# A change to a kernel

A Trainium2 kernel in raw Bass. Each change is traced through the code before it is run; then its result is given, and at the end why.

## The inputs

From the reference program:

~~~python
kernel_name = 'mk_decoder_postln_d2_seqx_r8_0e399c'
~~~

The reference program's inputs, by name, type and shape:

~~~text
x: float32 [4, 256, 128]
ctx_1024: float32 [4, 64, 128]
fside_BxSxS2_0: float32 [4, 256, 64]
mask_BxSxS2_ff0: float32 [4, 256, 64]
L0_attn_Wq: float32 [128, 128]
L0_attn_bq: float32 [128]
L0_attn_Wk: float32 [128, 128]
L0_attn_bk: float32 [128]
L0_attn_Wv: float32 [128, 128]
L0_attn_bv: float32 [128]
L0_attn_Wo: float32 [128, 128]
L0_attn_bo: float32 [128]
L0_attn_et_gate: float32 [1, 1, 1]
L0_attn_is_gate: float32 [1, 1, 1]
L0_attn_time_bias: float32 [1, 1, 500]
L0_xattn_Wq: float32 [128, 128]
L0_xattn_bq: float32 [128]
L0_xattn_Wk: float32 [128, 128]
L0_xattn_bk: float32 [128]
L0_xattn_Wv: float32 [128, 128]
L0_xattn_bv: float32 [128]
L0_xattn_Wo: float32 [128, 128]
L0_xattn_bo: float32 [128]
L0_ffn_router_w: float32 [8, 128]
L0_ffn_w1: float32 [8, 256, 128]
L0_ffn_w2: float32 [8, 128, 256]
L1_attn_Wq: float32 [128, 256]
L1_attn_Wk: float32 [128, 256]
L1_attn_Wv: float32 [128, 128]
L1_attn_Wo: float32 [128, 128]
L1_attn_lambda_q1: float32 [8]
L1_attn_lambda_k1: float32 [8]
L1_attn_lambda_q2: float32 [8]
L1_attn_lambda_k2: float32 [8]
L1_attn_gamma: float32 [128]
L1_attn_beta: float32 [128]
L1_xattn_Wq: float32 [128, 128]
L1_xattn_Wk: float32 [128, 128]
L1_xattn_Wv: float32 [128, 128]
L1_xattn_gate: float32 [1, 16, 1, 1]
L1_xattn_ln_g: float32 [128]
L1_xattn_ln_b: float32 [128]
L1_xattn_Wp: float32 [128, 128]
L1_xattn_bp: float32 [128]
L1_ffn_sg_w: float32 [256, 128]
L1_ffn_su_w: float32 [256, 128]
L1_ffn_sd_w: float32 [128, 256]
L1_ffn_router_w: float32 [8, 128]
L1_ffn_routing_bias: float32 [8]
L1_ffn_wg: float32 [8, 256, 128]
L1_ffn_wu: float32 [8, 256, 128]
L1_ffn_wd: float32 [8, 128, 256]
~~~

## The kernel

This version passes the check below. Parts that the changes do not touch are left out, as marked.

~~~python
from contextlib import ExitStack
import concourse.bass as bass
from concourse import mybir
F32 = mybir.dt.float32
BF16 = mybir.dt.bfloat16
U32 = mybir.dt.uint32
ACT = mybir.ActivationFunctionType
ALU = mybir.AluOpType
AX = mybir.AxisListType
P = 128
B, T, D = 4, 256, 128
TC = 64
H, HD = 16, 8
QT = T // P
E, HID = 8, 256
HH = HID // P
STRIP = 32
G4 = P // STRIP
NPROD = 6
KPART = (0, 0, 1, 0, 2, 1)
QPART = (0, 1, 0, 2, 0, 1)
SROWS = NPROD * HD
MROWS = 3
SCALE = float(HD) ** -0.5
EXPERTS = {"f0": E, "f1": E + 1}
AFTER = 4
LAMBDA_INIT = 0.8 - 0.6 * 2.718281828459045 ** (-0.3 * 11)
EPS = 1e-5
TB = 500
TOP = -1.0
KINDS = ("a0", "x0", "f0", "d1", "x1", "f1")
UNITS = [(kind, b) for kind in KINDS for b in range(B)]
HEADS = {"a0": H, "x0": H, "d1": 2 * H, "x1": H}
KEYS = {"a0": T, "x0": TC, "d1": T, "x1": TC + T}
ATT = [u for u, (k, _) in enumerate(UNITS) if k[0] != "f"]
ORDER_A = {u: n for n, u in enumerate(ATT)}
def a_items(kind):
    if kind == "x0":
        return [(g, 0) for g in range(H // G4)]
    if kind == "x1":
        return [(s, qt) for s in range(H) for qt in range(QT)]
    return [(s, 0) for s in range(HEADS[kind])]
def b_items(kind, g):
    s0 = G4 * g
    if kind == "x0":
        return [("c", s0), ("c", s0 + 2)]
    if kind == "x1":
        return [("c", s0), ("c", s0 + 2)] + [("s", s0 + j) for j in range(G4)]
    return [("s", s0 + j) for j in range(G4)]
def groups(kind):
    return HEADS[kind] // G4
def turned(u):
    return QT * groups(UNITS[u][0]) // 4
AT_ONT, AT_WO, AT_XT, AT_PREP = 5, 6, 7, 8
FIRST_EXPERTS, AT_EXPERTS = 20, 8
def order():
    def expert_steps(u):
        return [("route", u, 0)] + [("ffn", u, e) for e in range(EXPERTS[UNITS[u][0]])] + [("ffn_end", u, 0)]
    def chain(us):
        queue = []
        now = [0]
        def due(until=None):
            while queue and (queue[0][0] <= now[0] or until is not None):
                step = queue.pop(0)[1]
                yield step
                if step[:2] == ("ffn_end", until):
                    return
        yield "xt", us[0], 0
        yield "prep", us[0], 0
        if UNITS[us[0]][0] == "a0":
            yield "setup_bias", 0, 0
        yield "amax", us[0], (0, 1)
        yield "mneg", us[0], 0
        yield "vprep", us[0], 0
        yield "xt", us[1], 0
        yield "prep", us[1], 0
        yield "vprep", us[1], 0
        for n, u in enumerate(us):
            kind = UNITS[u][0]
            G = groups(kind)
            more, mixed = n + 1 < len(us), kind == "a0"
            items = [(g, i) for g in range(G) for i in range(len(b_items(kind, g)))]
            N = len(items)
            also = {}
            if n:
                for k in range(turned(us[n - 1])):
                    also.setdefault(1 + k, []).append(("post", us[n - 1], k))
                if not mixed:
                    also.setdefault(AT_ONT * N // 16, []).append(("ont", us[n - 1], 0))
                    also.setdefault(AT_WO * N // 16, []).append(("wo", us[n - 1], 0))
            if n + 2 < len(us):
                also.setdefault(AT_XT * N // 16, []).append(("xt", us[n + 2], 0))
                also.setdefault(AT_PREP * N // 16, []).append(("prep", us[n + 2], 0))
            if mixed and n == 2:
                also.setdefault(N // 2, []).append(("setup_cross", 0, 0))
            late = N // AFTER
            for k, (g, i) in enumerate(items):
                yield "bexp", u, (g, i)
                if more and k >= late:
                    yield "amax", us[n + 1], (k - late, N - late)
                if i == 1 and g:
                    yield "pv", u, g - 1
                for step in also.get(k, ()):
                    if step[0] == "xt" and UNITS[step[1]][0] == "d1":
                        yield from due(step[1] - B)
                    yield step
                    if step[0] == "wo" and UNITS[step[1]][0] in ("x0", "x1"):
                        steps = expert_steps(step[1] + B)
                        queue += [(n + 1 if j < FIRST_EXPERTS else n + 1 + AT_EXPERTS / 16, st)
                                  for j, st in enumerate(steps)]
                now[0] = n + (k + 1) / (N + 1)
                yield from due()
            if more:
                yield "mneg", us[n + 1], 0
            now[0] = n + 1
            yield from due()
            yield "pv", u, G - 1
            if n + 2 < len(us):
                yield "vprep", us[n + 2], 0
        for k in range(turned(us[-1])):
            yield "post", us[-1], k
            now[0] += 1 / 16
            yield from due()
        for u in us if UNITS[us[0]][0] == "a0" else us[-1:]:
            yield "ont", u, 0
            yield "wo", u, 0
        if UNITS[us[-1]][0] == "x1":
            yield from due(us[-1] + B - 1)
            yield from expert_steps(us[-1] + B)
    for kinds in (("a0",), ("x0", "d1", "x1")):
        yield from chain([u for u, (k, _) in enumerate(UNITS) if k in kinds])
X_COUNT = {u: n + 1 for n, u in enumerate(u for step, u, _ in order() if step in ("wo", "ffn_end"))}
def part_of(u, part):
    n, m = part
    items = len(a_items(UNITS[u][0]))
    return items * n // m, items * (n + 1) // m
class Banks:
    def __init__(self, ctx, nc):
        self.full = [ctx.enter_context(nc.semaphore(f"bank{i}_full")) for i in range(8)]
        self.free = [ctx.enter_context(nc.semaphore(f"bank{i}_free")) for i in range(8)]
        self.uses = [0] * 8
        self.place = {}
        self.turn = {}
    def take(self, pe, key, pool):
        t = self.turn.get(pool, 0)
        self.turn[pool] = t + 1
        i = pool[t % len(pool)]
        n = self.uses[i]
        self.uses[i] = n + 1
        self.place[key] = (i, n)
        if n:
            pe.wait_ge(self.free[i], n)
        return i
    def await_full(self, eng, key):
        i, n = self.place[key]
        eng.wait_ge(self.full[i], n + 1)
        return i
    def await_read(self, eng, key):
        i, n = self.place[key]
        eng.wait_ge(self.free[i], n + 1)
POOL_A, POOL_B, POOL_O, POOL_M = (0, 1), (2, 3), (4, 5), (6, 7)
def decoder(nc, I, out):
    with ExitStack() as ctx:
        def sb(name, shape, dt=F32):
            return ctx.enter_context(nc.sbuf_tensor(name, shape, dt))
        def sem(name):
            return ctx.enter_context(nc.semaphore(name))
        banks = Banks(ctx, nc)
        PS = ctx.enter_context(nc.psum_tensor("PS", [P, 8, 512], F32))
        scr = nc.dram_tensor("parts_scratch", (4, 3, 2 * P, TC + T), BF16).ap()
        mix = nc.dram_tensor("mix_scratch", (H, B, T, HD), F32)
        ext_d = nc.dram_tensor("bias_scratch", (1, 512), F32)
        X = sb("X", [P, B, QT, D])
        C = sb("C", [TC, B, D])
        ctxT = sb("ctxT", [P, B, TC])
        ident = sb("ident", [P, P])
        identb = sb("identb", [P, P], BF16)
        flip = sb("flip", [P, P])
        W = {}
        for n, w in (("a0_q", D), ("a0_k", D), ("a0_v", D), ("a0_o", D), ("x0_q", D), ("x0_k", D), ("x0_v", D),
                     ("x0_o", D), ("d1_q", 2 * D), ("d1_k", 2 * D), ("d1_v", D), ("d1_o", D), ("x1_q", D),
                     ("x1_k", D), ("x1_v", D), ("x1_o", D), ("f0_r", E), ("f1_r", E)):
            W[n] = sb("w_" + n, [P, w])
        FW = sb("FW", [P, 2 * (E + 1) * HID])
        w1 = FW[:, 0:E * HID].rearrange("p (e i) -> p e i", i=HID)
        w2 = FW[:, E * HID:2 * E * HID].rearrange("p (e t d) -> p e t d", t=HH, d=D)
        wg = FW[:, 0:(E + 1) * HID].rearrange("p (e i) -> p e i", i=HID)
        wu = FW[:, (E + 1) * HID:2 * (E + 1) * HID].rearrange("p (e i) -> p e i", i=HID)
        wd = sb("wd", [P, E + 1, HH, D])
        cols = {n: sb("c_" + n, [P, 1]) for n in ("a0_q", "a0_k", "x0_q", "x0_k")}
        rows = {n: sb("r_" + n, [P, D]) for n in ("a0_v", "a0_o", "x0_v", "x0_o", "d1_g", "d1_b", "x1_g",
                                                   "x1_b", "x1_o")}
        rbias = sb("rbias", [P, E])
        gate_t = sb("gate_t", [P, H])
        gates = sb("gates", [P, 2])
        lam4 = sb("lam4", [P, 4, HD])
        lam = sb("lam", [P, 8])
        neghalf = sb("neghalf", [P, 2])
        iota8 = sb("iota8", [P, E])
        ones3 = sb("ones3", [MROWS, 512], BF16)
        PR = sb("PR", [P, 12, 512])
        win = PR[:, 0, :].rearrange("p (q t) -> p q t", t=T)
        bias_n = PR[:, 1, :]
        bias_t = PR[:, 2, :]
        fs = PR[:, 4, :].rearrange("p (b q t) -> p b q t", b=B, t=TC)
        fm = PR[:, 5, :].rearrange("p (b q t) -> p b q t", b=B, t=TC)
        fst = PR[0:TC, 10:12, :].rearrange("p x (b t) -> p (x b) t", t=T)
        hid = [sb(f"hid{i}", [P, 3 * QT * T // 2]) for i in range(2)]
        bias_np, bias_tp = (h[:, :].bitcast(BF16).rearrange("p (c t) -> p c t", c=3) for h in hid)
        sig = sb("sig", [P, 3 * B * QT * TC // 2])
        fsp = sig[:, :].bitcast(BF16).rearrange("p (b c t) -> p b c t", b=B, c=3)
        fstp = sb("fstp", [TC, B, 3, T], BF16)
        xT = sb("xT", [P, B, T])
        ctx0 = sb("ctx0", [P, B, P])
        qf = sb("qf", [P, 2 * T])
        kf = sb("kf", [P, 2 * T])
        rf = sb("rf", [P, 2 * T])
        vf = sb("vf", [P, 2 * T])
        hs = [h[:, 0:HH * T] for h in hid]
        sg = [sig[:, 0:HH * T], vf[:, :]]
        qp = sb("qp", [P, 3, 2 * T], BF16)
        kp = sb("kp", [P, 3, 2 * T], BF16)
        QS = sb("QS", [P, 2, 2 * H, T], BF16)
        KS = sb("KS", [P, 2, 2 * H * T], BF16)
        VX = sb("VX", [P, 2, 3, H, STRIP])
        v0 = sb("v0", [P, B, D])
        mx = sb("mx", [P, 2, 2 * H])
        mf = sb("mf", [2 * H, T])
        mr = sb("mr", [2 * H, T])
        mp = sb("mp", [2 * H, 3, T], BF16)
        OR = sb("OR", [P, 8, T])
        on = sb("on", [P, QT, D])
        cm = sb("cm", [P, QT, D])
        onb = sb("onb", [P, QT, D], BF16)
        tmp = sb("tmp", [P, H, HD])
        rs = sb("rs", [P, H])
        OT = sb("OT", [P, QT, P])
        y = sb("y", [P, QT, D])
        st = sb("st", [P, 6])
        mv = sb("mv", [P, QT, 2])
        ve = sb("ve", [P, QT])
        rstd = sb("rstd", [P, QT])
        acc = sb("acc", [P, QT, D])
        lg = sb("lg", [P, QT, E])
        le = sb("le", [P, QT, E])
        top = sb("top", [P, QT, 8])
        topi = sb("topi", [P, QT, 8], U32)
        topf = sb("topf", [P, QT, 8])
        gt = sb("gt", [P, QT, 8])
        gate = sb("gate", [P, B, QT, E])
        in_first = sem("in_first")
        in_a0 = sem("in_a0")
        in_cross = sem("in_cross")
        in_rest = sem("in_rest")
# ... lines 255 to 287 left out
        def kstack(u):
            kind, _ = UNITS[u]
            n = KEYS[kind]
            return ks_view[ORDER_A[u] % 2][:, 0:HEADS[kind] * n].rearrange("p (s t) -> p s t", t=n)
        AU = ORDER_A
# ... lines 293 to 300 left out
        def p_slot(u, g, i):
            return ((groups_before[u] + g) % 2) * 6 + i
        def p_count(u, g):
            return pbanks_before[u] + sum(len(b_items(UNITS[u][0], x)) for x in range(g + 1))
# ... lines 305 to 316 left out
        def ks_count(u):
            return kdmas[u]
        def last_b(u):
            g = groups(UNITS[u][0]) - 1
            return ("b", u, g, len(b_items(UNITS[u][0], g)) - 1)
        def prev(u, k=1):
            return ATT[AU[u] - k] if AU[u] >= k else None
        def sent_dmas(u):
            return sum(3 * (HEADS[UNITS[v][0]] // H) for v in ATT if v <= u)
        def last_t(u):
            return ("t", u, QT - 1, groups(UNITS[u][0]) // 4 - 1)
        block = ctx.enter_context(nc.Block())
        def weight(*names):
            return [(W[n][:, :], I["w_" + n]) for n in names]
        def column(*names):
            return [(cols[n][:, :], I["c_" + n]) for n in names]
        def row(*names):
            return [(rows[n][:, :], I["r_" + n].partition_broadcast(P)) for n in names]
# ... lines 335 to 355 left out
        def _(pe):
            def mm(o, l, r, start, stop):
                return pe.matmul(o, l, r, start=start, stop=stop, skip_group_check=True)
            pe.wait_ge(in_first, N_FIRST)
            pe.wait_ge(consts, 1)
            def setup_bias():
                pe.wait_ge(win_in, 16 * QT)
                i = banks.take(pe, "bn", POOL_M)
                for qt in range(QT):
                    last = mm(PS[:, i, qt * T:(qt + 1) * T], flip[:, :], win[:, qt, :], True, True)
                last.then_inc(banks.full[i], 1)
                i = banks.take(pe, "bt", POOL_M)
                for kt in range(QT):
                    for qt in range(QT):
                        last = mm(PS[:, i, kt * T + qt * P:kt * T + (qt + 1) * P], win[:, qt, kt * P:(kt + 1) * P],
                                  flip[:, :], True, True)
                last.then_inc(banks.full[i], 1)
# ... lines 373 to 386 left out
            def tokens(u):
                kind, b = UNITS[u]
                if kind != "a0":
                    pe.wait_ge(x_new, X_COUNT[u - B])
                i = banks.take(pe, ("xt", u), POOL_M)
                for qt in range(QT):
                    last = pe.transpose(PS[:, i, qt * P:(qt + 1) * P], X[:, b, qt, :], ident[:, :])
                last.then_inc(banks.full[i], 1)
# ... lines 395 to 464 left out
            def mneg(u):
                n = HEADS[UNITS[u][0]]
                banks.await_read(pe, ("a", u, len(a_items(UNITS[u][0])) - 1))
                i = banks.take(pe, ("m", u), POOL_M)
                for qt in range(QT):
                    last = pe.transpose(PS[0:n, i, qt * P:(qt + 1) * P], mx[:, qt, 0:n], ident[:, :])
                last.then_inc(banks.full[i], 1)
# ... lines 472 to 497 left out
            def pv(u, g):
# ... lines 499 to 504 left out
                V = VX[:, AU[u] % 2]
# ... lines 506 to 521 left out
            def post(u, k):
                kind, b = UNITS[u]
                gs = groups(kind)
                if k == 0:
                    for g in range(gs):
                        banks.await_read(pe, ("o", u, g))
                qt, half = divmod(k, gs // 4)
                i = banks.take(pe, ("t", u, qt, half), POOL_M)
                for g in range(4):
                    last = pe.transpose(PS[:, i, g * P:(g + 1) * P], OR[:, 4 * half + g, qt * P:(qt + 1) * P],
                                        ident[:, :])
                last.then_inc(banks.full[i], 1)
            def ont(u):
                kind, b = UNITS[u]
                if kind == "a0":
                    pe.wait_ge(mix_in, 16 * (u + 1))
                else:
                    pe.wait_ge(on_ready, AU[u] + 1)
                src = cm if kind == "a0" else on
                i = banks.take(pe, ("ont", u), POOL_M)
                for qt in range(QT):
                    last = pe.transpose(PS[:, i, qt * P:(qt + 1) * P], src[:, qt, :], ident[:, :])
                last.then_inc(banks.full[i], 1)
            def wo(u):
                kind, b = UNITS[u]
                banks.await_read(pe, ("ont", u))
                i = banks.take(pe, ("wo", u), POOL_M)
                for qt in range(QT):
                    last = mm(PS[:, i, qt * D:(qt + 1) * D], OT[:, qt, :], W[kind + "_o"][:, :], True, True)
                last.then_inc(banks.full[i], 1)
            def route(u):
                kind, b = UNITS[u]
                tokens(u)
                banks.await_read(pe, ("xt", u))
                x = xT[:, b, :]
                if kind == "f0":
                    pe.wait_ge(in_rest, N_REST)
                i = banks.take(pe, ("r", u), POOL_M)
                for qt in range(QT):
                    last = mm(PS[:, i, qt * E:(qt + 1) * E], x[:, qt * P:(qt + 1) * P], W[kind + "_r"][:, :], True, True)
                last.then_inc(banks.full[i], 1)
            def up(u, e):
                kind, b = UNITS[u]
                x = xT[:, b, :]
                if kind == "f1":
                    pe.wait_ge(late_in, 16 * len(late))
                for j, (name, w) in enumerate([("h", w1)] if kind == "f0" else [("g", wg), ("u", wu)]):
                    i = banks.take(pe, (name, u, e), (POOL_A, POOL_B)[j])
                    for t in range(HH):
                        last = mm(PS[:, i, t * T:(t + 1) * T], w[:, e, t * P:(t + 1) * P], x, True, True)
                    last.then_inc(banks.full[i], 1)
            def down(u, e):
                kind, b = UNITS[u]
                w = w2 if kind == "f0" else wd
                ne = e_before[u] + e
                banks.await_read(pe, ("h" if kind == "f0" else "u", u, e))
                i = banks.take(pe, ("y", u, e), POOL_O)
                for qt in range(QT):
                    for t in range(HH):
                        last = mm(PS[:, i, qt * D:(qt + 1) * D],
                                  hs[ne % 2][:, t * T + qt * P:t * T + (qt + 1) * P], w[:, e, t, :],
                                  t == 0, t == HH - 1)
                last.then_inc(banks.full[i], 1)
# ... lines 585 to 622 left out
            def setup_rest():
                act.wait_ge(in_rest, N_REST)
                act.activation(gate_t[:, :], gate_t[:, :], ACT.Tanh).then_inc(act_set, 1)
                act.wait_ge(lam_sums, 1)
                act.activation(lam[:, 2:4], lam[:, 0:2], ACT.Exp).then_inc(act_set, 1)
            def bexp(u, g, n):
                kind, b = UNITS[u]
                if n == 0 and groups_before[u] + g >= 2:
                    u2, g2 = (u, g - 2) if g >= 2 else (prev(u), groups(UNITS[prev(u)][0]) + g - 2)
                    banks.await_full(act, ("o", u2, g2))
                what, s = b_items(kind, g)[n]
                i = banks.await_full(act, ("b", u, g, n))
                pr = P if what == "s" else TC - (kind == "x1")
                act.activation(PR[0:pr, p_slot(u, g, n), :], PS[0:pr, i, :], ACT.Exp).then_inc(banks.free[i], 1)
            def pv(u, g):
                if g == 0 and prev(u) is not None:
                    banks.await_full(act, last_t(prev(u)))
                i = banks.await_full(act, ("o", u, g))
                act.copy(OR[:, g, :], PS[:, i, 0:T]).then_inc(banks.free[i], 1)
            def ont(u):
                i = banks.await_full(act, ("ont", u))
                act.copy(OT[:, :, :], PS[:, i, 0:QT * P].rearrange("p (q t) -> p q t", t=P)).then_inc(banks.free[i], 1)
            def route(u):
                kind, b = UNITS[u]
                act.wait_ge(rt_in, f_units.index(u) + 1)
                if kind == "f0":
                    act.activation(gt[:, :, 1], gt[:, :, 0], ACT.Tanh, scale=0.5).then_inc(rt_exp, 1)
                else:
                    act.activation(le[:, :, :], lg[:, :, :], ACT.Exp, scale=-1.0).then_inc(rt_exp, 1)
# ... lines 652 to 664 left out
            def mneg(u):
                n = HEADS[UNITS[u][0]]
                act.wait_ge(mp_ready, AU[u] + 1)
                if AU[u] < 2:
                    act.wait_ge(zeroed, 1)
                    act.wait_ge(cleared, 3)
                for p in range(MROWS):
                    act.dma_start(QS[SROWS + p:SROWS + p + 1, AU[u] % 2, 0:n, :], mp[0:n, p, :]).then_inc(m_in, 16)
# ... lines 673 to 693 left out
            def link(ins):
                nlink[0] += 1
                ins.then_inc(p_chain, 1)
                pool.wait_ge(p_chain, nlink[0])
# ... lines 698 to 709 left out
            def parts(u, src, dst, w, ready, done, sent):
                n = AU[u]
                pool.wait_ge(ready, n + 1)
                if n:
                    pool.wait_ge(sent, 16 * sent_dmas(prev(u)))
                x = src[:, 0:w]
                link(pool.tensor_copy(dst[:, 0, 0:w], x))
                link(pool.tensor_tensor(rf[:, 0:w], x, dst[:, 0, 0:w], ALU.subtract))
                link(pool.tensor_copy(dst[:, 1, 0:w], rf[:, 0:w]))
                pool.tensor_tensor(dst[:, 2, 0:w], rf[:, 0:w], dst[:, 1, 0:w], ALU.subtract).then_inc(done, 1)
                pool.wait_ge(done, n + 1)
            npow = [0]
            def power():
                npow[0] += 1
                pool.wait_ge(var_ready, npow[0])
                pool.tensor_tensor(rstd[:, :], ve[:, :], neghalf[:, :], ALU.pow).then_inc(rstd_ready, 1)
# ... lines 726 to 755 left out
            def send(u, par, parts_sb, ready, out_sem, which, in_sem, tiles):
                sp.wait_ge(ready, AU[u] + 1)
                if AU[u] >= 2:
                    sp.wait_ge(in_sem, 16 * NPROD * (AU[u] - 1))
                d = scr[2 * par + which]
                for (t0, tn, row, col) in tiles:
                    for p in range(3):
                        sp.dma_start(d[p, row:row + P, col:col + tn], parts_sb[:, p, t0:t0 + tn]).then_inc(out_sem, 16)
            def stack(u, par, out_sem, dst, which, in_sem, n, c0):
                d = scr[2 * par + which]
                sp.wait_ge(out_sem, 16 * sent_dmas(u))
                for j, p in enumerate((QPART, KPART)[which]):
                    src = d[p, 0:n * HD, 0:c0].rearrange("(s d) t -> d s t", d=HD)
                    sp.dma_start(dst[j * HD:(j + 1) * HD], src).then_inc(in_sem, 16)
# ... lines 770 to 813 left out
            def link(ins):
                nlink[0] += 1
                ins.then_inc(v_chain, 1)
                dve.wait_ge(v_chain, nlink[0])
            def parts(src, dst, tmp_, last=None):
                link(dve.tensor_copy(dst[0], src))
                link(dve.tensor_tensor(tmp_, src, dst[0], ALU.subtract))
                link(dve.tensor_copy(dst[1], tmp_))
                ins = dve.tensor_tensor(dst[2], tmp_, dst[1], ALU.subtract)
                if last is None:
                    link(ins)
                else:
                    ins.then_inc(last, 1)
# ... lines 827 to 860 left out
            def setup_rest():
                dve.wait_ge(in_rest, N_REST)
                link(dve.tensor_tensor(lam4[:, 0, :], lam4[:, 0, :], lam4[:, 1, :], ALU.mult))
                link(dve.tensor_tensor(lam4[:, 2, :], lam4[:, 2, :], lam4[:, 3, :], ALU.mult))
                dve.tensor_reduce(lam[:, 0:2], lam4[:, 0:4:2, :], AX.X, ALU.add).then_inc(lam_sums, 1)
                dve.wait_ge(act_set, 3)
                link(dve.tensor_scalar(lam[:, 5:6], lam[:, 3:4], -LAMBDA_INIT, None, ALU.add))
                link(dve.tensor_tensor(lam[:, 5:6], lam[:, 5:6], lam[:, 2:3], ALU.subtract))
# ... lines 869 to 888 left out
                def to_vx(rows_, kt, c):
                    o = VX[0:rows_, par, kt, :, 0:HD]
                    src = PS[0:rows_, i, c * D:(c + 1) * D].rearrange("p (h d) -> p h d", d=HD)
                    if kind in ("a0", "x0"):
                        return dve.tensor_tensor(o, src, rows[kind + "_v"][0:rows_, :].rearrange("p (h d) -> p h d", d=HD),
                                                 ALU.add)
                    return dve.tensor_copy(o, src)
# ... lines 896 to 924 left out
            def mneg(u):
                n = HEADS[UNITS[u][0]]
                i = banks.await_full(dve, ("m", u))
                if AU[u]:
                    dve.wait_ge(m_in, 16 * MROWS * AU[u])
                dve.tensor_scalar(mf[0:n, :], PS[0:n, i, 0:T], -1.0, TOP, ALU.mult, ALU.add).then_inc(banks.free[i], 1)
                banks.await_read(dve, ("m", u))
                parts(mf[0:n, :], [mp[0:n, p, :] for p in range(3)], mr[0:n, :], mp_ready)
                dve.wait_ge(mp_ready, AU[u] + 1)
            nvar = [0]
            def hold(ins):
                nlink[0] += 1
                n = nlink[0]
                ins.then_inc(v_chain, 1)
                yield
                dve.wait_ge(v_chain, n)
# ... lines 941 to 1065 left out
            def ffn(u, e):
                if UNITS[u][0] == "f1":
                    ne = e_before[u] + e
                    i = banks.await_full(dve, ("u", u, e))
                    banks.await_read(dve, ("g", u, e))
                    banks.await_full(dve, ("y",) + flat_e[ne - 2])
                    dve.tensor_tensor(hs[ne % 2], PS[:, i, :], sg[ne % 2], ALU.mult).then_inc(banks.free[i], 1)
                if e:
                    add_expert(u, e - 1)
            def ffn_end(u):
                kind, b = UNITS[u]
                add_expert(u, EXPERTS[kind] - 1)
                link(dve.tensor_tensor(y[:, :, :], acc[:, :, :], X[:, b, :, :], ALU.add))
                for _ in norm([y[:, qt, :] for qt in range(QT)], [X[:, b, qt, :] for qt in range(QT)], done=x_new):
                    pass
                dve.wait_ge(x_new, X_COUNT[u])
# ... lines 1082 to 1111 left out
def kernel(**inputs):
# ... lines 1113 to 1140 left out
    for name, v in a.items():
        v = np.ascontiguousarray(v)
        arrays["in_" + name] = v
        I[name] = nc.dram_tensor("in_" + name, v.shape, mybir.dt.from_np(v.dtype), kind="ExternalInput").ap()
    out = nc.dram_tensor("out_0", (B, T, D), F32, kind="ExternalOutput").ap()
# ... lines 1146 to 1149 left out
~~~

## The check

Each version is built for the chip and then run in the instruction-level simulator with its race detector on. The run must end, and the outputs must be finite and agree with the reference within bounds. A version can fail by a data race, a semaphore race, a deadlock, NaN or inf, wrong values, a read of memory that it has not written, or a refusal by the build. The simulator fills memory that was never written with NaN and refuses most reads of bytes that still belong to an earlier tile. The race detector takes semaphore waits and drains, with what follows from them, as order. Queue order serves between TensorE's matmuls and transposes, except in the row-tile case below; on another engine it does not order a compute instruction's write after an earlier compute instruction's read, whatever the distance. It also counts as data races, when nothing orders them, two engines on one PSUM bank and 32-partition quadrant, reads included; two matmuls from different row tiles of one tiling mode into one bank and quadrant; and two Pool instructions in which different Q7 cores both read or both write the same 16 partitions, the cores being counted from each operand's start partition. A wait on an engine's compute instruction covers its earlier compute instructions. Most reads of SBUF or PSUM bytes last written under another tensor's name are refused, padding included.

## Change 1, to the kernel above

~~~diff
--- before.py
+++ after.py
@@ -51,7 +51,7 @@
     return HEADS[kind] // G4
 def turned(u):
     return QT * groups(UNITS[u][0]) // 4
-AT_ONT, AT_WO, AT_XT, AT_PREP = 5, 6, 7, 8
+AT_ONT, AT_WO, AT_XT, AT_PREP = 3, 4, 5, 6
 FIRST_EXPERTS, AT_EXPERTS = 20, 8
 def order():
     def expert_steps(u):
~~~

### Trace

1. The diff has a single hunk, which changes `AT_ONT, AT_WO, AT_XT, AT_PREP` from 5, 6, 7, 8 to 3, 4, 5, 6. These feed only the `also.setdefault(AT_* * N // 16, ...)` lines in `chain`. They therefore move the steps `ont`, `wo` (previous unit) and `xt`, `prep` (unit n+2) among the `bexp` items. Affected through order: the POOL_M banks 6 and 7, `on`, `OT`, `xT`, and the semaphores `on_ready`, `x_new` and the bank full/free pairs. No shape or byte count changes.

2. Items per unit are N = groups × `len(b_items)`. a0: 4×4 = 16. x0: 4×2 = 8. d1: 8×4 = 32. x1: 4×6 = 24.
   Positions ont/wo/xt/prep:
   - x0: old 2/3/3/4, new 1/2/2/3.
   - d1: old 10/12/14/16, new 6/8/10/12.
   - x1: old 7/9/10/12, new 4/6/7/9.
   - a0 (xt and prep only): old 7/8, new 5/6.

3. The `post` steps do not move: `also.setdefault(1 + k, [])` for `k in range(turned(us[n - 1]))`. `turned` is 2·groups//4, so 2 for a0, x0 and x1, and 4 for d1. The last post of a previous x0 or x1 unit is at item 2, and that of a previous d1 unit at item 4.
   Question: does `ont` still follow every `post` of the same unit?
   - d1 units: ont at 6, posts end at 2 or 4. In order.
   - x1 units: ont at 4. After a d1 unit, list 4 is [post 3, ont], since posts are appended first. In order.
   - x0 units with n = 1, 2, 3: the previous unit is x0 with posts at 1 and 2. List 1 becomes [post 0, ont] and list 2 becomes [post 1, wo, xt]. Here `ont` precedes post 1. The old list 2 was [post 1, ont].

4. First occurrence: the second chain, n = 1, current unit 5 (x0, b=1), previous unit 4 (x0, b=0). The PE sequence is post(4,0), ont(4), later post(4,1).
   In `post`, `qt, half = divmod(k, gs // 4)` with gs = 4 gives qt = k, half = 0. So post(4,0) transposes only queries 0–127 into bank ("t",4,0,0), and post(4,1) supplies ("t",4,1,0).

5. `ont(4)` on PE takes the else branch: `pe.wait_ge(on_ready, AU[u] + 1)`. AU[4] = 4, so the wait is for 5. It then transposes `src[:, qt, :]` with `src = on` for both qt. The tile `on` is [P, QT, D], and its half qt = 1 derives from ("t",4,1,0).

6. Who raises `on_ready`? The DVE body of `post` and `norm` lies in the omitted lines 941 to 1065. The count `AU[u] + 1` implies one increment per attention unit, guarding both halves of `on`. Could the fifth increment arrive before post(4,1)? A producer that completes `on` must await `full` of ("t",4,1,0). Its only increment is `last.then_inc(banks.full[i], 1)` in PE's post(4,1), which stands behind the wait on the same PE queue. A wait there blocks what follows on that queue; the tensor queue's reordering is described only for pulling weight loads ahead of in-flight matmuls, not for passing a semaphore wait.

7. The cycle is then: PE holds at `on_ready >= 5`; the finished `on` of unit 4 needs bank ("t",4,1,0) full; that bank is filled by a PE instruction after the wait. Could an earlier surplus release it? Units 0 to 3 are the only earlier attention units, giving 4 under the one-per-unit count. An early increment after post 0 would instead expose an unwritten or stale half of `on`, which does not fit the guard in passing code.

8. Does the build stop earlier? `banks.place` is filled as PE's program is generated, and PE's `post` still takes every "t" key; `wo` still follows `ont` in x0 (items 1 and 2). `X_COUNT` is recomputed from the same `order()`, and the relative order of `wo` steps is unchanged. No operand changes, so no refusal shows.

9. Remaining places. For n = 2 in the second chain, `xt` of unit 12 (d1) at item 2 first drains `due(8)`. Unit 8's expert steps were queued by wo(4) at n = 1 and are already emitted at the end of n = 1, so they still come before this `xt`. In the a0 chain, `xt` and `prep` move from items 7 and 8 to 5 and 6, still after the posts at 1 and 2 and in the same mutual order. Whether hidden `prep` code minds the earlier place cannot be seen; nothing printed shows a fault there.

10. The a0 chain should finish, after which the second chain is expected to stall at the first x0 successor: PE waits in ont(4) for a result that needs its own later post(4,1). This holds on every schedule, given one `on_ready` per unit. The one residue is the unseen line of that increment; if it came after post 0, stale data or a race would follow instead. The forecast is a hang.

Verdict before the run: it deadlocks (chance of passing: 3 in 100).

### Result

The version deadlocked.

~~~text
DeadlockException: Deadlock detected!
simulate(): machine quiescent with 9 timeline(s) still parked — deadlock:
  Core 0: DVE waits for PE, PE waits for DVE.
  Core 0: DVE is stuck at I-7860 (Reciprocal, kernel.py:972): bank7_full (Sem107) is 28 and must be >= 29. PE I-1476 (Matmult, kernel.py:531) would add 1, but comes 11 instructions after I-1463, where PE is stuck; 57 more instructions would add to it.
  Core 0: PE is stuck at I-1463 (EventSemaphore, just before kernel.py:543): on_ready (Sem144) is 4 and must be >= 5. DVE I-7864 (EventSemaphore, just before kernel.py:1010) would add 1, but comes 2 instructions after I-7860, where DVE is stuck; 11 more instructions would add to it.
  Core 0: SP is stuck at I-7085 (EventSemaphore, just before kernel.py:763): qp_ready (Sem136) is 7 and must be >= 8. PL I-6603 (TensorTensor, kernel.py:719) would add 1, but comes 5 instructions after I-6594, where PL is stuck; 8 more instructions would add to it.
  Core 0: ACT is stuck at I-5426 (TensorCopy, kernel.py:644): bank6_full (Sem106) is 28 and must be >= 29. PE I-1465 (Matmult, kernel.py:543) would add 1, but comes 2 instructions after I-1463, where PE is stuck; 58 more instructions would add to it.
  Core 0: PL is stuck at I-6594 (TensorTensor, kernel.py:725): var_ready (Sem147) is 4 and must be >= 5. DVE I-7878 (TensorScalarPtr, kernel.py:
~~~

## Trying a fix

Steps 3 to 7 found this fault: `AT_ONT` 3 puts `ont` at x0 item 1, before post 1 at item 2. PE at I-1463 has `on_ready` 4 and needs 5; DVE at I-7860 has `bank7_full` 28 and needs 29, which PE I-1476 would add. A repair must place `ont` at item 2 or later.

~~~diff
--- before.py
+++ after.py
@@ -52,5 +52,5 @@
 def turned(u):
     return QT * groups(UNITS[u][0]) // 4
-AT_ONT, AT_WO, AT_XT, AT_PREP = 3, 4, 5, 6
+AT_ONT, AT_WO, AT_XT, AT_PREP = 4, 4, 5, 6
 FIRST_EXPERTS, AT_EXPERTS = 20, 8
 def order():
~~~

With `AT_ONT` 4, `ont` falls at item 2, 8 and 6 of x0, d1 and x1, after the last `post` in each case, and still earlier than before in d1 and x1. At x0 item 2 the list becomes post 1, ont, wo, xt, so the bank order holds. The earlier `wo`, `xt` and `prep` in the second chain are new, and left-out DVE or `prep` code could object. That risk is moderate; a pass is expected. Chance of passing: 83 in 100.

The patched version passed the check.

The run confirms that `ont` at x0 item 2, listed after post 1, ends the hang, and that the earlier `wo`, `xt` and `prep` pass in the simulator; the patched version was not run on a chip. The patch cures the fault. It gives up the move of `ont` in x0 and part of it in d1 and x1. "must place `ont` at item 2 or later" holds for a unit that follows an x0 or x1 unit, with the posts left at `1 + k`; after a d1 unit the last post is at item 4, so `ont` must be at item 4 or later.

## Why change 1 failed

The rule that decides the case comes from PE's program and the message: an instruction behind a wait on one queue cannot satisfy that wait, directly or through another engine. Before the change, 5 gave x0 item 2 as well, where the `post` steps are appended to the list before `ont`; that order of appending protected it. The Trainium skill's page on debugging hangs lists unsatisfiable semaphore waits as a cause, so a chip would be expected to hang too.

The trace in hindsight. Steps 3 to 7 decided it, and they hold, as do the item positions in step 2. Step 6 inferred one `on_ready` increment per attention unit from left-out lines; the result fits it, and excludes step 10's residue, an increment after post 0. Step 9 left hidden `prep` code open. The failing run stopped before it could tell for the second chain; the patched version keeps `AT_XT` 5 and `AT_PREP` 6 and passes, so that doubt did not come true.

To carry over. When a fractional position such as `AT_ONT * N // 16` is moved, compute it for every N and compare it with the last of the fixed positions `1 + k` that the unit before gives: a consumer's wait must not precede, on the same queue, the producer it depends on through another engine.
